# A change to a kernel

A Trainium2 kernel in raw Bass. Each change is traced through the code before it is run; then its result is given, and at the end why.

## The inputs

From the reference program:

~~~python
kernel_name = 'mk_sandwich_d1_jaxref_r8_67650f'
_drawn_inputs = setup_inputs
def setup_inputs(seed: int=0):
    np.random.seed(seed)
    _w = jnp.asarray
    def _L0_attn_setup():
        import jax, jax.numpy as jnp
        import numpy as np
        B, T, C = (4, 512, 256)
        key = jax.random.key(seed)
        k0, k1, k2, k3 = jax.random.split(key, 4)
        s = 0.02
        x = jax.random.normal(k0, (B, T, C), jnp.float32)
        W_act = jax.random.normal(k1, (C, 2 * C), jnp.float32) * s
        W_val = jax.random.normal(k2, (C, C), jnp.float32) * s
        W_rec = jax.random.normal(k3, (C, 2 * C), jnp.float32) * s
        return {'x': x, 'W_act': W_act, 'W_val': W_val, 'W_rec': W_rec}
    _L0_attn_in = _L0_attn_setup()
    def _L0_ffn_setup():
        import jax, jax.numpy as jnp
        import numpy as np
        B, S, H = (2, 64, 256)
        E, I, K = (64, 176, 6)
        NS = 2
        SH_I = I * NS
        key = jax.random.key(seed)
        ks = jax.random.split(key, 6)
        s = 0.02
        return {'hidden_states': jax.random.normal(ks[0], (B, S, H), jnp.float32), 'gate_w': jax.random.normal(ks[1], (E, H), jnp.float32) * s, 'experts_w1': jax.random.normal(ks[2], (E, I, H), jnp.float32) * s, 'experts_w2': jax.random.normal(ks[3], (E, H, I), jnp.float32) * s, 'shared_gate_up': jax.random.normal(ks[4], (2 * SH_I, H), jnp.float32) * s, 'shared_down': jax.random.normal(ks[5], (H, SH_I), jnp.float32) * s}
    _L0_ffn_in = _L0_ffn_setup()
    _d = {'L0_attn_x': _L0_attn_in['x'], 'L0_attn_W_act': _L0_attn_in['W_act'], 'L0_attn_W_val': _L0_attn_in['W_val'], 'L0_attn_W_rec': _L0_attn_in['W_rec'], 'L0_ffn_gate_w': _L0_ffn_in['gate_w'], 'L0_ffn_experts_w1': _L0_ffn_in['experts_w1'], 'L0_ffn_experts_w2': _L0_ffn_in['experts_w2'], 'L0_ffn_shared_gate_up': _L0_ffn_in['shared_gate_up'], 'L0_ffn_shared_down': _L0_ffn_in['shared_down']}
    _x0 = _d['L0_attn_x']
    _d['L0_attn_x'] = jax.random.normal(jax.random.fold_in(jax.random.key(seed), 1), (2, 512, 256), dtype=_x0.dtype)
    del _x0
    return _d
def setup_inputs(seed=0):
    import zlib
    import numpy as np
    out = dict(_drawn_inputs(seed))
    spreads = {}
    factors = {}
    for name, (base, spread) in spreads.items():
        noise = np.random.default_rng([zlib.crc32(name.encode()), seed]).standard_normal(out[name].shape)
        drawn = base * np.exp(spread * noise) if base else spread * noise
        out[name] = jnp.asarray(drawn.astype(out[name].dtype))
    for name, factor in factors.items():
        out[name] = (out[name] * factor).astype(out[name].dtype)
    return out
~~~

## The kernel

This version passes the check below. Parts that the changes do not touch are left out, as marked.

~~~python
from contextlib import ExitStack
import concourse.bass as bass
from concourse import mybir
F32 = mybir.dt.float32
BF16 = mybir.dt.bfloat16
I32 = mybir.dt.int32
U32 = mybir.dt.uint32
U16 = mybir.dt.uint16
ALU = mybir.AluOpType
ACT = mybir.ActivationFunctionType
AX = mybir.AxisListType
P = 128
EPS = 1e-5
TOPK = 6
EXTRA = 2
RING = 8
SPAN = 1024
def moe_block(nc, x, w_act, w_rec, w_val, gate, pairs, w12, w2b, sgu, sd_a, sd_b, out):
    NTOK, C = x.shape
    NT = NTOK // P
    B = 2
    T = NTOK // B
    TB = T // P
    KC = C // P
    E = gate.shape[2]
    I = (w12.shape[2] - C) // KC
    IR = I - P
    HALF = 64
    PK = 2 * P + HALF + IR
    PW2 = KC * PK
    PW = pairs.shape[2]
    IS = sgu.shape[2] // 2
# ... lines 33 to 39 stand in the diff
    assert NT == 8 and KC == 2 and B == 2 and E % 2 == 0 and 0 < IR <= HALF and len(SC) == 3
    assert NTOK <= SPAN and PW == PW2 + 3 * C
    x_slots = nc.dram_tensor("x_slots", [E * SPAN + 2 * EXTRA * P, W], F32).ap()
    y_rows = nc.dram_tensor("y_rows", [YTRASH + (8 + EXTRA) * P, C], F32).ap()
    with ExitStack() as ctx:
        def sb(name, shape, dt=F32):
            return ctx.enter_context(nc.sbuf_tensor(name, shape, dt))
        def sem(name):
            return ctx.enter_context(nc.semaphore(name))
        bank = [ctx.enter_context(nc.psum_tensor(f"bank{i}", [P, 512], F32)) for i in range(8)]
        ident = sb("ident", [P, P])
        tri = sb("tri", [P, P], BF16)
        ones = sb("ones", [P, P], BF16)
        expert8 = sb("expert8", [P, TB, E], BF16)
# ... lines 54 to 66 left out
        x_sb = sb("x_sb", [P, NT, C])
        work = sb("work", [P, NT, C])
        work2 = sb("work2", [P, NT, C])
        early = sb("early", [P, 8 * W])
# ... lines 71 to 91 stand in the diff
        prob, cw = (r4_flat[:, NT * E * n:NT * E * (n + 1)].rearrange("p (c e) -> p c e", c=NT) for n in range(2))
        xz = r4_flat[:, 2 * NT * E:2 * NT * E + EXTRA * W].rearrange("p (n w) -> p n w", n=EXTRA)
        x2nT = sb("x2nT", [P, KC, NTOK])
        stats = sb("stats", [P, NT, 6])
# ... lines 96 to 100 left out
        nt0 = sb("nt0", [P, NT])
# ... lines 102 to 107 left out
        topk = sb("topk", [P, NT, 8])
# ... lines 109 to 111 left out
        wk = sb("wk", [P, NT, TOPK])
# ... lines 113 to 115 left out
        upto = sb("upto", [P, E])
        before = sb("before", [P, E])
        ext_no = sb("ext_no", [P, EXTRA, E])
        ext_e = sb("ext_e", [P, EXTRA, E])
        ext_a, ext_b, ext_m, ext_h = (attw[:, at:at + EXTRA * E].rearrange("p (n e) -> p n e", n=EXTRA)
                                      for at in range(12 * P, 16 * P, EXTRA * E))
        ext_s = sb("ext_s", [P, 3, EXTRA])
        ext_i = sb("ext_i", [P, 2 * EXTRA + 1], I32)
        ext_v = sb("ext_v", [P, EXTRA])
        ext_r = sb("ext_r", [P, EXTRA], U32)
        spare_no = sb("spare_no", [P, EXTRA])
# ... lines 127 to 134 left out
        lg_b, rank_b, count_b = bank[4], bank[5], bank[7]
        x_b, h_b, y_b = (bank[5], bank[7]), bank[0:2], (bank[2], bank[3], bank[4], bank[6])
# ... lines 137 to 148 left out
        norm_act = sem("norm_act")
# ... lines 150 to 181 left out
        count_ps = sem("count_ps")
        count_read = sem("count_read")
# ... lines 184 to 187 left out
        sent_first = [[sem(f"sent_first{u}_{p}") for p in range(3)] for u in range(2)]
        sent = [[sem(f"sent{k}_{p}") for p in range(2)] for k in range(TOPK)]
        token_done = sem("token_done")
# ... lines 191 to 195 left out
        dn_cp = sem("dn_cp")
        xg_in = [sem(f"xg_in{j}") for j in range(8)]
        w_ld = [sem(f"w_ld{j}") for j in range(2 * RING)]
        w_ext = [sem(f"w_ext{n}") for n in range(EXTRA)]
        ext_fill = sem("ext_fill")
        xz_in = [sem(f"xz_in{n}") for n in range(EXTRA)]
        tx_ps = sem("tx_ps")
        xT_done = sem("xT_done")
        h_ps = sem("h_ps")
        h_done = sem("h_done")
# ... lines 206 to 218 stand in the diff
        o_h = sem("o_h")
        o_y_ps = sem("o_y_ps")
        o_y = sem("o_y")
        def scattered(s):
            return 16 * (s // 8 + 1)
        UNIT = (range(0, TB), range(TB, TB + 2), range(TB + 2, NT))
        def is_extra(s):
# ... lines 226 to 231 stand in the diff
            return 16 * (1 + (q >= 2 * RING))
        QUADS = (2, 26)
        LATE = 4
        EXTRA_AT = 18
        in_loop = (*range(RING, RING + LATE), *range(2 * RING, E // 2))
        assert LATE * PW >= 5 * B * T
        UP = (1, 2, 4, 8)
        assert T % (2 * UP[-1]) == 0
        def parts(scratch, n):
            return tuple(scratch[:, k, 0:2 * n].rearrange("p (m n) -> p m n", m=2) for k in range(2))
        def factors(b, first, end, dist, scratch):
            n = (end - 1 - first) // (2 * dist) + 1
            return (Z[:, :, b, first:end:2 * dist], Z[:, :, b, first - dist:end - dist:2 * dist],
                    parts(scratch, n))
        CUT = 13 * T // 16
        def in_work(c):
            return work[:, c, :]
        def in_x(c):
            return x_sb[:, c, :]
        def in_sum(c):
            return sum_b[c // 2][:, C * (c % 2):C * (c % 2) + C]
        def in_row(c):
            return rows[:, c, 0:C]
        block = ctx.enter_context(nc.Block())
        @block.sync
        def _(sp):
            xt = x.rearrange("(c p) d -> p c d", p=P)
            for k in range(4):
                sp.dma_start(x_sb[:, 2 * k:2 * k + 2, :], xt[:, 2 * k:2 * k + 2, :]).then_inc(x_in[k], 16)
# ... lines 261 to 268 left out
            slots = x_slots[0:E * SPAN].rearrange("(e r) w -> r e w", r=SPAN)[0:P]
            sp.dma_start(x_slots[E * SPAN:E * SPAN + EXTRA * P].rearrange("(n r) w -> r n w", r=P), empty_rows[:, 0:EXTRA, :]
# ... lines 271 to 273 left out
            yr = y_rows[0:YTRASH].rearrange("(k p c) d -> p k c d", k=TOPK, c=NT)
            def load_pair(q):
                sp.dma_start(w_all[:, home(q), :], pairs[q]).then_inc(w_ld[home(q)], 16)
            def load_rows(s):
                sp.dma_start(xg[:, s % 8, :], x_slots[SPAN * s:SPAN * s + P, :]).then_inc(xg_in[s % 8], 16)
            for q in (*range(RING), *range(RING + LATE, 2 * RING)):
                load_pair(q)
            for p in range(3):
                sp.wait_ge(sent_first[0][p], 16 * TOPK * TB // 3)
                sp.wait_ge(sent_first[1][p], 16 * TOPK * 2 // 3)
            for s in range(8):
                if s < TOPK:
                    for p in range(2):
                        sp.wait_ge(sent[TOPK - 1 - s][p], 16)
                load_rows(s)
            def extra_rows(n):
                sp.wait_ge(ext_fill, 16 * EXTRA)
                r = sp.value_load(ext_i[0:1, EXTRA + n:EXTRA + n + 1], min_val=0, max_val=E * SPAN + (EXTRA - 1) * P)
                sp.dma_start(xz[:, n, :], x_slots[bass.ds(r, P), :]).then_inc(xz_in[n], 16)
            def extra_expert(n):
                return sp.value_load(ext_i[0:1, n:n + 1], min_val=0, max_val=E - 1)
            def extra_first(n, e):
                by_k = w12[bass.ds(e, 1)].rearrange("e p n -> p (e n)")[:, 0:KC * I].rearrange("p (k i) -> p k i", k=KC)
# ... lines 297 to 299 left out
            def extra_second(n, e):
                one = w12[bass.ds(e, 1)].rearrange("e p n -> p (e n)")
                sp.dma_start(wx[:, PW2 + C * n:PW2 + C * n + C], one[:, KC * I:KC * I + C]).then_inc(w_ext[n], 16)
# ... lines 303 to 309 stand in the diff
                        extra_rows(n)
                    elif s == EXTRA_AT + 8 * n + 2:
                        e = extra_expert(n)
# ... lines 313 to 315 left out
                n = 2 * ((s - LATE) // 5) + ((s - LATE) % 5 == 2)
                if s >= LATE and (s - LATE) % 5 in (0, 2) and n < len(in_loop):
                    q = in_loop[n]
# ... lines 319 to 324 stand in the diff
                    sp.wait_ge(scat[s % 8], scattered(s))
                for k in range(TOPK):
                    sp.dma_start(yr[:, k], zeros[:].unsqueeze(1).to_broadcast([P, NT, C])).then_inc(y_zero, 16)
                sp.wait_ge(y_zero, 16 * TOPK)
                with sp.Fori(0, E) as e:
# ... lines 330 to 347 stand in the diff
        def _(pool):
            pool.memset(ident[:], 0.0).then_inc(consts, 1)
            pool.wait_ge(consts, 1)
            pool.affine_select(out=ident[:], in_=ident[:], compare_op=ALU.not_equal, fill=1.0, base=0,
# ... lines 352 to 355 left out
            pool.memset(ones[:], 1.0).then_inc(consts, 1)
            pool.wait_ge(consts, 6)
            pool.affine_select(out=tri[:], in_=ones[:], compare_op=ALU.is_gt, fill=0.0, base=0,
# ... lines 359 to 366 left out
            pool.iota(spare_no[:], [[P, EXTRA]], base=E * SPAN, channel_multiplier=0,
                      allow_small_or_imprecise_dtypes=True).then_inc(consts, 1)
            pool.iota(turn_no[:, 0:TB], [[TOPK * NTOK + 1, TB]], base=TOPK * NTOK, channel_multiplier=NT,
                      allow_small_or_imprecise_dtypes=True).then_inc(consts, 1)
            pool.iota(turn_no[:, TB:NT], [[2, 2], [TOPK * NTOK + 1, 2]], base=TOPK * NTOK + TB, channel_multiplier=NT,
                      allow_small_or_imprecise_dtypes=True).then_inc(consts, 1)
            pool.memset(below[:, :, E:E + 2], 2e38).then_inc(consts, 1)
            pool.iota(expert8[:], [[0, TB], [SPAN // P, E]], base=0, channel_multiplier=0,
                      allow_small_or_imprecise_dtypes=True).then_inc(consts, 1)
            pool.iota(ext_no[:], [[1, EXTRA], [0, E]], base=0, channel_multiplier=0,
                      allow_small_or_imprecise_dtypes=True).then_inc(consts, 1)
            pool.iota(ext_e[:], [[0, EXTRA], [1, E]], base=0, channel_multiplier=0,
                      allow_small_or_imprecise_dtypes=True).then_inc(consts, 1)
            steps = [0]
            def mark(ins):
                steps[0] += 1
                ins.then_inc(pool_chain, 1)
            def link(ins):
                mark(ins)
                pool.wait_ge(pool_chain, steps[0])
            def scale(b, t0):
# ... lines 388 to 395 left out
                link(pool.tensor_tensor(Z[:, :, b, t0:], Z[:, :, b, t0:],
                                        inv[:, b:b + 1, t0:].to_broadcast([P, 2, T - t0]), ALU.mult))
            def level(b, first, dist):
                hi, lo, (pr, pi) = factors(b, first, T, dist, prod_pool)
                n = hi.shape[2]
                mark(pool.tensor_tensor(pr, lo[:, 0:1].to_broadcast([P, 2, n]), hi, ALU.mult))
                link(pool.tensor_tensor(pi, lo[:, 1:2].to_broadcast([P, 2, n]), hi[:, ::-1], ALU.mult))
                mark(pool.tensor_tensor(hi[:, 0], pr[:, 0], pi[:, 0], ALU.subtract))
# ... lines 404 to 410 left out
            def send(u):
                pool.wait_ge(slot_done, u + 1)
                wide = len(UNIT[u])
                for n in range(TOPK * wide):
                    k, c = TOPK - 1 - n // wide, UNIT[u][n % wide]
                    if n >= 3 and u < 2:
                        pool.wait_ge(sent_first[u][n % 3], 16 * (n // 3))
                    if n >= 3 and u == 2:
                        pool.wait_ge(sent[TOPK - 1 - (n - 3) // 2][(n - 3) % 2], 16)
                    pool.indirect_dma_start(x_slots, bass.IndirectOffsetOnAxis(
                        ap=slot_i[:, c, k:k + 1], axis=0), rows[:, c, :], None
# ... lines 422 to 426 left out
            for s in range(NB):
                if s == 4:
# ... lines 429 to 431 left out
                    pool.iota(xz[:, :, C:W].bitcast(U16), [[P, EXTRA], [0, E]], base=YTRASH + 8 * P, channel_multiplier=1
                              ).then_inc(pos_done, 1)
                    pool.wait_ge(pos_done, 2)
                    for n in range(EXTRA):
                        pool.indirect_dma_start(x_slots, bass.IndirectOffsetOnAxis(
                            ap=ext_r[:, n:n + 1], axis=0), xz[:, n, :], None).then_inc(ext_fill, 16)
                pool.wait_ge(y_done, s + 1)
# ... lines 439 to 444 stand in the diff
                act.wait_ge(var_done, q + 1)
                act.activation(rs0[:, c0:c0 + n], ve[:, c0:c0 + n], ACT.Abs_reciprocal_sqrt).then_inc(rs_act, 1)
            def normalise(q, dst, src, c0, first=2, n=TB):
                act.wait_ge(rstd_done, q + 1)
                act.wait_ge(shift_done, q + 1)
                for c in range(c0 + first, c0 + n):
                    act.activation(dst(c), src(c), ACT.Identity, bias=shift[:, c:c + 1],
                                   scale=rstd[:, c:c + 1]).then_inc(norm_act, 1)
# ... lines 453 to 474 left out
            def gate_silu(n):
                rows = SC[n % 3][1]
# ... lines 477 to 479 left out
                act.activation(gsil[0:rows, n % 2, :], bank[2 * (n % 2)][0:rows, :], ACT.Silu).then_inc(gu_sil, 1)
            def copy_down(k):
                act.wait_ge(dn_ps, k + 1)
                act.activation(work[:, 2 * k:2 * k + 2, :], dn_b[k][:].rearrange("p (c d) -> p c d", c=2),
                               ACT.Copy).then_inc(dn_cp, 1)
            def turned(u):
                first, n, w = UNIT[u][0], len(UNIT[u]), P * (UNIT[u][0] % TB)
# ... lines 487 to 492 left out
            for k in range(KC):
                act.wait_ge(xnT_ps, k + 1)
                act.activation(xnT[:, k, 0, 1:T + 1], bank[k][:], ACT.Copy).then_inc(xnT_act, 1)
# ... lines 496 to 500 left out
            act.activation(xnT[:, 1, 1, 1:T + 1], bank[3][:], ACT.Copy).then_inc(xnT_act, 1)
# ... lines 502 to 533 left out
            for t in range(NP):
# ... lines 535 to 542 left out
                for s in (2 * t, 2 * t + 1):
                    if E // 2 <= s < E // 2 + LOW * NT:
                        c, k = divmod(s - E // 2, LOW)
                        act.wait_ge(wk_done, 1)
                        act.activation(diag[:, c, k, :], ident[:], ACT.Copy, scale=wk[:, c, k:k + 1]).then_inc(diag_done, 1)
            act.wait_ge(ext_done, 1)
            with act.If(act.value_load(ext_i[0:1, 2 * EXTRA:2 * EXTRA + 1], min_val=0, max_val=1)):
                act.wait_ge(y_ps, NP)
                with act.Fori(0, E * NT) as n:
                    act.wait_ge(o_h_ps, n + 1)
                    act.activation(hT[:, 0, 0:P], h_b[0][:, 0:P], ACT.Silu).then_inc(o_h, 1)
                    act.activation(hT_r[0:IR, 0, :], h_b[0][0:IR, P:2 * P], ACT.Silu).then_inc(o_h, 1)
# ... lines 555 to 558 left out
        def _(pe):
            WARM = 30
            def turn(b, src, dst):
                for k in range(KC):
                    for j in range(TB):
                        mm = pe.transpose(dst[k][:, P * j:P * j + P], src(TB * b + j)[:, P * k:P * k + P], ident[:])
                    yield mm
            def turn_unit(u):
                first, b = UNIT[u][0], UNIT[u][0] // TB
                for k in range(KC):
                    for c in UNIT[u]:
                        mm = pe.transpose(x2T_b[b][k][:, P * (c % TB):P * (c % TB) + P], in_row(c)[:, P * k:P * k + P],
                                          ident[:])
                    mm.then_inc(x2T_ps, 1)
            def product_z(b):
                for m in range(2):
                    for k in range(2 * KC):
                        late = k // KC
                        mm = pe.matmul(bank[4 + 2 * b + m][:], wact_sb[:, k, m, :], xnT[:, k % KC, b, late:late + T],
                                       start=(k == 0), stop=(k == 2 * KC - 1))
                    mm.then_inc(z_ps, 1)
            def product_r(c):
                b, j = c // TB, c % TB
                for k in range(2 * KC):
                    at = P * j + k // KC
                    mm = pe.matmul(bank[c // 2][:, C * (c % 2):C * (c % 2) + C], xnT[:, k % KC, b, at:at + P],
                                   wrec_sb[:, k, :], start=(k == 0), stop=(k == 2 * KC - 1))
                if c % 2:
                    mm.then_inc(r_ps, 1)
            def product_v(k):
                for c in (2 * k, 2 * k + 1):
                    b = c // TB
                    for m in range(2):
                        mm = pe.matmul(bank[4 + c // 2][:, C * (c % 2):C * (c % 2) + C],
                                       Z[:, m, b, P * (c % TB):P * (c % TB) + P], wval_sb[:, m, :],
                                       start=(m == 0), stop=(m == 1))
                mm.then_inc(v_ps, 1)
            def logits(u):
                for c in UNIT[u]:
                    for k in range(KC):
                        mm = pe.matmul(bank[4][:, E * c:E * c + E], x2nT[:, k, P * c:P * c + P], gate_sb[:, k, :],
                                       start=(k == 0), stop=(k == KC - 1))
                mm.then_inc(lg_ps, 1)
            def down(k):
                for c in (2 * k, 2 * k + 1):
                    for j, (_, rows) in enumerate(SC):
                        w = sda_sb[:, j, :] if j < 2 else sdb_sb[:]
                        mm = pe.matmul(dn_b[k][:, C * (c % 2):C * (c % 2) + C],
                                       hidT[0:rows, j, P * c:P * c + P], w, start=(j == 0), stop=(j == 2))
                mm.then_inc(dn_ps, 1)
            def gate_up(n, gs=(0, 1)):
                half, (at, rows) = n // 3, SC[n % 3]
# ... lines 611 to 614 left out
                for g in gs:
                    for k in range(KC):
                        mm = pe.matmul(bank[2 * (n % 2) + g][0:rows, :], sgu_sb[:, k, IS * g + at:IS * g + at + rows],
                                       x2nT[:, k, T * half:T * half + T], start=(k == 0), stop=(k == KC - 1))
                if g == 1:
                    mm.then_inc(gu_ps, 1)
            def rank(u):
# ... lines 622 to 625 left out
                for t in range(1, z):
                    c0 = max(a, t)
                    pe.matmul(rank_b[:, E * c0:E * z], ones[:], mask[:, c0 - t:z - t, :].rearrange("p c e -> p (c e)"),
                              start=False, stop=False)
# ... lines 630 to 639 stand in the diff
            pe.wait_ge(consts, 8)
            for _ in range(WARM):
                pe.transpose(bank[7][:, 0:P], ident[:], ident[:])
            pe.wait_ge(norm_dve, 2)
            pe.wait_ge(norm_act, 2)
            for mm in turn(0, in_work, bank[0:2]):
                mm.then_inc(xnT_ps, 1)
# ... lines 647 to 650 left out
            pe.wait_ge(norm_act, 4)
            for mm in turn(1, in_work, bank[2:4]):
                mm.then_inc(xnT_ps, 1)
# ... lines 654 to 669 left out
            pe.wait_ge(norm_act, 8)
# ... lines 671 to 691 left out
            pe.wait_ge(norm_act, 10)
# ... lines 693 to 698 left out
            pe.wait_ge(norm_act, 12)
# ... lines 700 to 718 left out
            pe.wait_ge(dn_cp, 1)
            down(2)
            pe.wait_ge(dn_cp, 2)
# ... lines 722 to 738 left out
            def rest(t):
                w = weights(2 * t)
                for k in range(KC):
                    for i in range(2):
                        r, n = HALF * i, (HALF, IR)[i]
                        at = PK * k + 2 * P + r
                        mm = pe.matmul(h_b[t % 2][r:r + n, 2 * P:3 * P], w[:, at:at + n],
                                       xT[:, t % 4, i, k, :], start=(k == 0), stop=(k == KC - 1))
                mm.then_inc(h_ps, 1)
            def output(*ts):
# ... lines 749 to 756 left out
                for t in ts:
                    for i in range(2):
                        mm = pe.matmul(y_b[2 * (t % 2) + i][:, 0:C], hT[:, t % 4, P * i:P * i + P],
                                       weights(2 * t)[:, PW2 + C * i:PW2 + C * i + C], start=False, stop=True)
                    mm.then_inc(y_ps, 1)
            def turn_rows(t):
                if t >= 2:
                    pe.wait_ge(xT_done, t - 1)
                for i in range(2):
                    s = 2 * t + i
                    if is_extra(s):
                        pe.wait_ge(xz_in[s - X0], 16)
                    else:
                        pe.wait_ge(xg_in[expert(s) % 8], 16 * (expert(s) // 8 + 1))
                    src = xz[:, s - X0, :] if is_extra(s) else xg[:, expert(s) % 8, :]
                    for k in range(KC):
                        at = C * i + P * k
                        mm = pe.transpose(x_b[t % 2][:, at:at + P], src[:, P * k:P * k + P], ident[:])
                mm.then_inc(tx_ps, 1)
            pe.wait_ge(rank_read, 3)
            pe.wait_ge(count_read, 1)
            pe.wait_ge(dn_cp, 4)
# ... lines 779 to 797 left out
            for t in range(QUADS[1], NP):
                if t > QUADS[1] and t + 1 < NP:
# ... lines 800 to 802 left out
                if t == QUADS[1]:
                    output(t - 2, t - 1)
                else:
# ... lines 806 to 812 stand in the diff
                pe.matmul(h_b[0][:], ident[:], x2nT[:, 0, 0:T], start=True, stop=True)
            pe.wait_ge(ext_done, 1)
            with pe.If(pe.value_load(ext_i[0:1, 2 * EXTRA:2 * EXTRA + 1], min_val=0, max_val=1)):
                with pe.Fori(0, E) as e:
                    pe.wait_ge(o_ld, 32 * e + 32)
                    for c in range(NT):
                        for k in range(KC):
                            pe.matmul(h_b[0][:, 0:P], ow12[:, I * k:I * k + P], x2nT[:, k, P * c:P * c + P],
                                      start=(k == 0), stop=(k == KC - 1))
                        for k in range(KC):
                            mm = pe.matmul(h_b[0][0:IR, P:2 * P], ow12[:, I * k + P:I * k + I],
                                           x2nT[:, k, P * c:P * c + P], start=(k == 0), stop=(k == KC - 1))
                        mm.then_inc(o_h_ps, 1)
                        pe.wait_ge(o_h, 2 * NT * e + 2 * c + 2)
                        pe.wait_ge(o_y, NT * e + c + 1)
                        pe.matmul(y_b[0][:, 0:C], hT[:, 0, 0:P], ow12[:, KC * I:KC * I + C], start=True, stop=False)
                        pe.matmul(y_b[0][:, 0:C], hT_r[0:IR, 0, :], ow2b, start=False, stop=True).then_inc(o_y_ps, 1)
# ... lines 830 to 850 stand in the diff
            count = [0]
            def mark(ins):
                count[0] += 1
                ins.then_inc(d, 1)
            def settle():
                dve.wait_ge(d, count[0])
            def link(ins):
                mark(ins)
                settle()
            def stats_of(src, cs):
                for c in cs:
                    mark(dve.bn_stats(stats[:, c, :], src(c)))
                settle()
                for c in cs:
                    mark(dve.bn_aggr(mv[:, c, :], stats[:, c, :]))
            def variances(c0, n=TB):
                settle()
                cs = slice(c0, c0 + n)
                dve.tensor_scalar(ve[:, cs], mv[:, cs, 1], EPS, None, ALU.add).then_inc(var_done, 1)
            def sharpen(q, c0, n=TB):
                cs = slice(c0, c0 + n)
                dve.wait_ge(rs_act, q + 1)
                link(dve.scalar_tensor_tensor(nt0[:, cs], rs0[:, cs], -0.5, rs0[:, cs], ALU.mult, ALU.mult))
                link(dve.tensor_tensor(nt1[:, cs], nt0[:, cs], ve[:, cs], ALU.mult))
                dve.scalar_tensor_tensor(rstd[:, cs], nt1[:, cs], 1.5, rs0[:, cs], ALU.add, ALU.mult
                                         ).then_inc(rstd_done, 1)
                dve.wait_ge(rstd_done, q + 1)
                dve.scalar_tensor_tensor(shift[:, cs], mv[:, cs, 0], -1.0, rstd[:, cs], ALU.mult, ALU.mult
# ... lines 879 to 883 left out
            for b in range(B):
# ... lines 885 to 887 left out
                variances(TB * b)
                sharpen(b, TB * b)
                normalise(b, in_work, in_x, TB * b)
            dve.wait_ge(xnT_ps, 3)
            dve.tensor_copy(xnT[:, 0, 1, 1:T + 1], bank[2][:]).then_inc(xnT_dve, 1)
# ... lines 893 to 911 left out
            def gate_up(n):
                half, rows = n // 3, SC[n % 3][1]
                dve.wait_ge(gu_sil, n + 1)
                dve.tensor_tensor(hidT[0:rows, n % 3, T * half:T * half + T], gsil[0:rows, n % 2, :],
                                  bank[2 * (n % 2) + 1][0:rows, :], ALU.mult).then_inc(gu_mul, 1)
# ... lines 917 to 940 left out
            def added(k):
                cs = slice(2 * k, 2 * k + 2)
                dve.wait_ge(norm_dve, 5 + 2 * k)
                dve.wait_ge(norm_act, 5 + 2 * k)
                link(dve.tensor_tensor(x_sb[:, cs, :], x_sb[:, cs, :], work[:, cs, :], ALU.add))
                stats_of(in_x, (2 * k, 2 * k + 1))
            def columns(u):
                first, n, w = UNIT[u][0], len(UNIT[u]), P * (UNIT[u][0] % TB)
                dve.wait_ge(x2T_ps, 2 * u + 1)
                dve.tensor_copy(x2nT[:, 0, P * first:P * (first + n)], x2T_b[first // TB][0][:, w:w + P * n]
# ... lines 951 to 953 left out
            def choose(h):
                cs = UNIT[h]
                at = slice(cs[0], cs[-1] + 1)
# ... lines 957 to 960 left out
                for c in cs:
                    mark(dve.max(top8[:, c, :], below[:, c, :]))
                settle()
                for c in cs:
                    mark(dve.match_replace(left[:, c, :], top8[:, c, :], below[:, c, :], 3e38))
                settle()
                dve.tensor_scalar(mask[:, at, :], left[:, at, 0:E], 2.5e38, None, ALU.is_gt).then_inc(mask_done, 1)
                dve.wait_ge(mask_done, h + 1)
                link(dve.tensor_tensor_scan(prob[:, at, :].rearrange("p c e -> p (c e)"),
                                            mask[:, at, :].rearrange("p c e -> p (c e)"), zeros[:, 0:E * len(cs)],
                                            0.0, ALU.add, ALU.add))
                mark(dve.scalar_tensor_tensor(rows[:, at, C:W].bitcast(U16), prob[:, at, :], -float(NTOK),
                                              turn_no[:, at].unsqueeze(2).to_broadcast([P, len(cs), E]), ALU.mult, ALU.add))
            def place(h):
                cs = UNIT[h]
                at = slice(cs[0], cs[-1] + 1)
# ... lines 977 to 980 left out
                dve.wait_ge(rank_read, h + 1)
                for c in cs:
                    mark(dve.max(topk[:, c, :], key[:, c, :]))
# ... lines 984 to 989 stand in the diff
                if n == 0:
                    dve.wait_ge(lg_exp, 1)
                    link(dve.tensor_tensor(cw, prob, mask[:], ALU.mult))
                elif n == 1:
                    link(dve.tensor_reduce(wsum[:], cw, AX.X, ALU.add))
                elif n == 2:
                    link(dve.reciprocal(wnorm[:], wsum[:]))
                elif n == 3:
                    link(dve.tensor_tensor(cw, cw, wnorm[:].unsqueeze(2).to_broadcast(every), ALU.mult))
                elif n % 3 == 1:
                    link(dve.tensor_tensor(prob, key[:], topk[:, :, k:k + 1].to_broadcast(every), ALU.is_equal))
                elif n % 3 == 2:
                    link(dve.tensor_tensor(prob, prob, cw, ALU.mult))
                elif k < TOPK - 1:
                    link(dve.tensor_reduce(wk[:, :, k], prob, AX.X, ALU.add))
                else:
                    dve.tensor_reduce(wk[:, :, k], prob, AX.X, ALU.add).then_inc(wk_done, 1)
            shape = [P, EXTRA, E]
            before_b, upto_b = before[:].unsqueeze(1).to_broadcast(shape), upto[:].unsqueeze(1).to_broadcast(shape)
            count_all = total[:].unsqueeze(1).to_broadcast(shape)
            def count_blocks():
                dve.wait_ge(count_ps, 1)
                dve.tensor_copy(total[:], count_b[:, 0:E]).then_inc(count_read, 1)
                dve.wait_ge(count_read, 1)
                link(dve.tensor_scalar(full_i[:], total[:], float(P - 1), None, ALU.add))
                link(dve.tensor_scalar(full_i[:], full_i[:], 7, None, ALU.arith_shift_right))
# ... lines 1016 to 1021 stand in the diff
                link(dve.scalar_tensor_tensor(ext_m, ext_no[:], 1.0, before_b, ALU.add, ALU.subtract))
                link(dve.tensor_tensor(ext_a, ext_a, ext_b, ALU.mult))
                link(dve.tensor_tensor(ext_b, ext_a, ext_e[:], ALU.mult))
                link(dve.tensor_reduce(ext_s[:, 0, :], ext_b, AX.X, ALU.add))
                mark(dve.tensor_tensor(ext_h, ext_e[:], ext_s[:, 0, :].unsqueeze(2).to_broadcast(shape), ALU.is_equal))
                link(dve.scalar_tensor_tensor(ext_b, ext_e[:], float(SPAN // P), ext_m, ALU.mult, ALU.add))
                link(dve.scalar_tensor_tensor(ext_b, ext_b, -float(E * SPAN // P), ext_no[:], ALU.add, ALU.subtract))
                link(dve.tensor_tensor(ext_b, ext_a, ext_b, ALU.mult))
                link(dve.tensor_reduce(ext_s[:, 1, :], ext_b, AX.X, ALU.add))
                link(dve.scalar_tensor_tensor(ext_b, ext_m, -float(P), count_all, ALU.mult, ALU.add))
                link(dve.tensor_tensor(ext_b, ext_a, ext_b, ALU.mult))
                link(dve.tensor_reduce(ext_s[:, 2, :], ext_b, AX.X, ALU.add))
                mark(dve.tensor_copy(ext_i[:, 0:EXTRA], ext_s[:, 0, :]))
                link(dve.scalar_tensor_tensor(ext_s[:, 1, :], ext_s[:, 1, :], float(P), spare_no[:], ALU.mult, ALU.add))
                mark(dve.tensor_copy(ext_i[:, EXTRA:2 * EXTRA], ext_s[:, 1, :]))
                link(dve.tensor_scalar(ext_v[:], ext_s[:, 2, :], row_no[:, 0:1], None, ALU.is_le))
                link(dve.scalar_tensor_tensor(ext_s[:, 1, :], ext_s[:, 1, :], -float(EXTRA * P), spare_no[:],
                                              ALU.add, ALU.subtract))
# ... lines 1040 to 1046 stand in the diff
            running_max(0)
            dve.tensor_scalar(Z[:, :, 0, CUT:], Z[:, :, 0, CUT:], 1.0, None, ALU.add).then_inc(z_plus, 1)
            dve.wait_ge(inv_act, 1)
            dve.wait_ge(pk, 1)
# ... lines 1051 to 1054 left out
            for m in range(2):
                mark(dve.scalar_tensor_tensor(Z[:, m, 0, 0:CUT], Z[:, m, 0, 0:CUT], 1.0, v, ALU.add, ALU.mult))
            settle()
# ... lines 1058 to 1061 left out
            for dist in UP[::-1]:
                level(0, 3 * dist - 1, T, dist)
            dve.tensor_copy(nt0[:, 0:1], nt0[:, 0:1]).then_inc(kv_done, 1)
# ... lines 1065 to 1074 left out
            mark(dve.scalar_tensor_tensor(Z[:, 0, 1, :], Z[:, 0, 1, :], 1.0, v, ALU.add, ALU.mult))
            choose(0)
            mark(dve.scalar_tensor_tensor(Z[:, 1, 1, :], Z[:, 1, 1, :], 1.0, v, ALU.add, ALU.mult))
            settle()
            place(0)
            for dist in UP:
                level(1, 2 * dist - 1, T, dist)
            scan_blocks(1)
            dve.tensor_copy(nt0[:, 0:1], nt0[:, 0:1]).then_inc(scan_mid, 1)
            level(1, 3 * UP[-1] - 1, T, UP[-1])
            for dist in UP[-2::-1]:
                level(1, 3 * dist - 1, T, dist)
            dve.tensor_copy(nt0[:, 0:1], nt0[:, 0:1]).then_inc(kv_done, 1)
# ... lines 1088 to 1109 left out
            normalise(7, in_row, in_x, 6, 1)
            choose(1)
            columns(2)
            place(1)
# ... lines 1114 to 1119 stand in the diff
            gate_up(3)
            dve.wait_ge(consts, 18)
            count_blocks()
            find_extra()
            gate_up(4)
            gate_up(5)
            def take_rows(t):
# ... lines 1127 to 1131 left out
                if is_extra(s):
                    link(dve.tensor_tensor(ext_h, ext_h, xz[:, :, C:W].bitcast(U16), ALU.mult))
                    link(dve.tensor_reduce(ext_s[:, 2, :], ext_h, AX.X, ALU.add))
                    dve.tensor_copy(token_i[:, s % 32:s % 32 + 2], ext_s[:, 2, :]).then_inc(token_done, 1)
                else:
                    at = 2 * (W * (expert(s) % 8) + C) + expert(s)
                    dve.tensor_copy(token_i[:, s % 32:s % 32 + 2], early[:].bitcast(U16)[:, at:at + 2 * W + 2:2 * W + 1]
                                    ).then_inc(token_done, 1)
            def take_output(t):
                dve.wait_ge(y_ps, t + 1)
                for s in (2 * t, 2 * t + 1):
# ... lines 1143 to 1148 stand in the diff
            take_rows(2)
            take_rows(3)
            take_output(1)
            for a in range(*QUADS, 2):
                take_rows(a + 2)
                take_rows(a + 3)
                for n in range(2 * a - 8, min(2 * a - 4, 4 + 3 * TOPK)):
# ... lines 1156 to 1160 left out
            for t in range(QUADS[1], NP):
                if t > QUADS[1] and t + 1 < NP:
                    take_rows(t + 1)
# ... lines 1164 to 1204 stand in the diff
    import concourse.bacc as bacc
    from concourse.bass_utils import run_bass_kernel_spmd
    x = np.asarray(L0_attn_x)
    bx, tx, C = x.shape
    KC = C // P
    E, I, _ = L0_ffn_experts_w1.shape
    IS = L0_ffn_shared_down.shape[1]
    def by_k(w):
        w = np.asarray(w)
        return w.T.reshape(w.shape[1] // P, P, w.shape[0]).transpose(1, 0, 2)
    w_act = by_k(L0_attn_W_act).reshape(P, 2 * KC, C // 2, 2).transpose(0, 1, 3, 2)
    w_val = np.asarray(L0_attn_W_val).T.reshape(C // 2, 2, C)
    w1 = np.asarray(L0_ffn_experts_w1).transpose(0, 2, 1).reshape(E, KC, P, I).transpose(0, 2, 1, 3)
    w2 = np.asarray(L0_ffn_experts_w2).transpose(0, 2, 1)
    sd = np.asarray(L0_ffn_shared_down).T
    IR, HALF = I - P, 64
# ... lines 1221 to 1223 left out
    first = np.concatenate([by_pair[..., 0, 0:P], by_pair[..., 1, 0:P], rest], axis=3).reshape(E // 2, P, -1)
    tail = np.zeros((E // 2, P, C), np.float32)
    tail[:, 0:IR], tail[:, HALF:HALF + IR] = w2[0::2, P:], w2[1::2, P:]
    arrays = {
# ... lines 1228 to 1232 left out
        "pairs": np.concatenate([first, w2[0::2, 0:P], w2[1::2, 0:P], tail], axis=2),
# ... lines 1234 to 1246 left out
~~~

## The check

Each version is built for the chip and then run in the instruction-level simulator with its race detector on. The run must end, and the outputs must be finite and agree with the reference within bounds. A version can fail by a data race, a semaphore race, a deadlock, NaN or inf, wrong values, a read of memory that it has not written, or a refusal by the build. The simulator fills memory that was never written with NaN and refuses most reads of bytes that still belong to an earlier tile. The race detector takes semaphore waits and drains, with what follows from them, as order. Queue order serves between TensorE's matmuls and transposes, except in the row-tile case below; on another engine it does not order a compute instruction's write after an earlier compute instruction's read, whatever the distance. It also counts as data races, when nothing orders them, two engines on one PSUM bank and 32-partition quadrant, reads included; two matmuls from different row tiles of one tiling mode into one bank and quadrant; and two Pool instructions in which different Q7 cores both read or both write the same 16 partitions, the cores being counted from each operand's start partition. A wait on an engine's compute instruction covers its earlier compute instructions. Most reads of SBUF or PSUM bytes last written under another tensor's name are refused, padding included.

## Change 1, to the kernel above

~~~diff
--- before.py
+++ after.py
@@ -33,7 +33,7 @@
     SC = [(0, P), (P, P), (2 * P, IS - 2 * P)]
     NB = E + EXTRA
     NP = NB // 2
-    X0 = E - 8
+    X0 = E - 20
     W = C + E // 2
     YTRASH = TOPK * NTOK
     assert EXTRA == 2 and X0 % 2 == 0
@@ -71,21 +71,23 @@
         xnT = early[:, 0:KC * B * (T + 1)].rearrange("p (k b t) -> p k b t", k=KC, b=B)
         xg = early[:].rearrange("p (n w) -> p n w", n=8)
         zbuf = sb("zbuf", [P, 2 * B * T])
+        late = sb("late", [P, 2, NT], BF16)
+        late_no = sb("late_no", [P, 1])
         Z = zbuf[:].rearrange("p (m b t) -> p m b t", m=2, b=B)
         yS = zbuf[:].rearrange("p (n d) -> p n d", n=8)
         rows = sb("rows", [P, NT, W])
+        part = rows[:].rearrange("p n w -> p (n w)")[:, 0:NT * C].rearrange("p (c d) -> p c d", c=NT)
         w_all = sb("w_all", [P, 2 * RING, PW])
         w_flat = w_all[:].rearrange("p j w -> p (j w)")
-        LOW = TOPK // 2
-        ya = [w_flat[:, NT * C * n:NT * C * (n + 1)].rearrange("p (c d) -> p c d", c=NT) for n in range(TOPK)]
-        yb = w_flat[:, 0:2 * NT * C].rearrange("p (k c d) -> p k c d", k=2, c=NT)
+        LOW = 2
+        ya = [w_flat[:, NT * C * n:NT * C * (n + 1)].rearrange("p (c d) -> p c d", c=NT) for n in range(TOPK)][::-1]
         def scan_part(n, k):
             at = RING * PW + B * T * n
             return w_flat[:, at:at + B * T].rearrange("p (k t) -> p k t", k=k)
         mag2, inv, peak = (scan_part(n, B) for n in range(3))
         prod, prod_pool = (scan_part(n, 2) for n in (3, 4))
         hidT = sb("hidT", [P, 3, NTOK])
-        diag = hidT[:].rearrange("p a t -> p (a t)").rearrange("p (c k t) -> p c k t", c=NT, k=LOW)
+        diag = hidT[:].rearrange("p a t -> p (a t)")[:, 0:NT * LOW * P].rearrange("p (c k t) -> p c k t", c=NT, k=LOW)
         empty_rows = hidT[:].rearrange("p a t -> p (a t)")[:, 0:8 * W].rearrange("p (n w) -> p n w", n=8)
         r4 = sb("r4", [P, NT, C])
         r4_flat = r4[:].rearrange("p c d -> p (c d)")
@@ -206,13 +208,15 @@
         y_ps = sem("y_ps")
         y_done = sem("y_done")
         scat = [sem(f"scat{j}") for j in range(8)]
-        ya_in = {k: sem(f"ya_in{k}") for k in range(2, TOPK)}
+        ya_in = {k: sem(f"ya_in{k}") for k in range(1, TOPK)}
         yb_in = [sem(f"yb_in{p}") for p in range(4)]
+        late_done = sem("late_done")
         wk_done = sem("wk_done")
         diag_done = sem("diag_done")
         high_done = sem("high_done")
         sum_ps = sem("sum_ps")
         fin_dve = sem("fin_dve")
+        fin_pool = sem("fin_pool")
         out_done = sem("out_done")
         o_ld = sem("o_ld")
         o_h_ps = sem("o_h_ps")
@@ -226,6 +230,11 @@
             return X0 <= s < X0 + EXTRA
         def expert(s):
             return s if s < X0 else s - EXTRA
+        def position(e):
+            return e if e < X0 else e + EXTRA
+        EARLY = (E - 11, E - 7)
+        def complete(k):
+            return position(EARLY[TOPK - 1 - k] if k >= 4 else E - 1 - k)
         def home(q):
             return q % (2 * RING)
         def loaded(q):
@@ -303,7 +312,7 @@
                 sp.dma_start(wx[HALF * n:HALF * n + IR, PW2 + 2 * C:PW],
                              w2b[bass.ds(e, 1)].rearrange("e p n -> p (e n)")).then_inc(w_ext[n], 16)
             for s in range(E - 8):
-                sp.wait_ge(token_done, s // 2 + 1)
+                sp.wait_ge(token_done, position(s) // 2 + 1)
                 load_rows(s + 8)
                 for n in range(EXTRA):
                     if s == EXTRA_AT + 8 * n:
@@ -319,6 +328,13 @@
                     if q >= 2 * RING:
                         sp.wait_ge(y_ps, q - 2 * RING + 1)
                     load_pair(q)
+            def landed(first, k):
+                for s in range(first, complete(k) + 1):
+                    sp.wait_ge(scat[s % 8], scattered(s))
+            landed(complete(5) - 7, 5)
+            sp.dma_start(ya[5], yr[:, 5]).then_inc(ya_in[5], 16)
+            landed(complete(5) + 1, 4)
+            sp.dma_start(ya[4], yr[:, 4]).then_inc(ya_in[4], 16)
             with sp.If(sp.value_load(ext_i[0:1, 2 * EXTRA:2 * EXTRA + 1], min_val=0, max_val=1)):
                 sp.wait_ge(y_ps, NP)
                 for s in range(NB - 8, NB):
@@ -330,18 +346,18 @@
                     sp.wait_ge(o_y, e * NT + 1)
                     sp.dma_start(ow12, w12[bass.ds(e, 1)].rearrange("e p n -> p (e n)")).then_inc(o_ld, 16)
                     sp.dma_start(ow2b, w2b[bass.ds(e, 1)].rearrange("e p n -> p (e n)")).then_inc(o_ld, 16)
-            for s in range(NB - TOPK - 8, NB - TOPK):
-                sp.wait_ge(scat[s % 8], scattered(s))
-            for k in range(TOPK)[::-1]:
-                s = NB - 1 - k
-                sp.wait_ge(scat[s % 8], scattered(s))
-                if k >= 2:
-                    sp.dma_start(ya[k], yr[:, k]).then_inc(ya_in[k], 16)
+            for k in (3, 2, 1):
+                landed(complete(k + 1) + 1, k)
+                sp.dma_start(ya[k], yr[:, k]).then_inc(ya_in[k], 16)
+            landed(complete(1) + 1, 0)
             for p in range(4):
-                sp.dma_start(yb[:, :, 2 * p:2 * p + 2, :], yr[:, 0:2, 2 * p:2 * p + 2, :]).then_inc(yb_in[p], 16)
+                sp.dma_start(ya[0][:, 2 * p:2 * p + 2, :], yr[:, 0, 2 * p:2 * p + 2, :]).then_inc(yb_in[p], 16)
             outv = out.rearrange("(c p) d -> p c d", p=P)
             for k in range(4):
-                sp.wait_ge(fin_dve, k + 1)
+                if k < 3:
+                    sp.wait_ge(fin_pool, k + 1)
+                else:
+                    sp.wait_ge(fin_dve, 1)
                 sp.dma_start(outv[:, 2 * k:2 * k + 2, :], work[:, 2 * k:2 * k + 2, :]).then_inc(out_done, 16)
             sp.wait_ge(out_done, 64)
         @block.gpsimd
@@ -439,6 +455,10 @@
                 pool.wait_ge(token_done, s // 2 + 1)
                 pool.indirect_dma_start(y_rows, bass.IndirectOffsetOnAxis(ap=token_i[:, s % 32:s % 32 + 1].bitcast(U32), axis=0),
                                         yS[:, s % 8, :], None).then_inc(scat[s % 8], 16)
+            for p in range(3):
+                cs = slice(2 * p, 2 * p + 2)
+                pool.wait_ge(norm_act, 14 + 2 * p)
+                pool.tensor_tensor(work[:, cs, :], work[:, cs, :], x_sb[:, cs, :], ALU.add).then_inc(fin_pool, 1)
         @block.scalar
         def _(act):
             def first_rsqrt(q, c0, n=TB):
@@ -630,10 +650,12 @@
                 pe.matmul(rank_b[:, E * a:E * z], ones[:], expert8[:, 0:z - a, :].rearrange("p c e -> p (c e)"),
                           start=False, stop=True).then_inc(rank_ps, 1)
             def counts():
+                pe.wait_ge(late_done, 1)
+                pe.matmul(count_b[:, E:E + 2 * NT], ones[:], late[:].rearrange("p k c -> p (k c)"), start=True, stop=True)
                 for t in range(NT):
                     mm = pe.matmul(count_b[:, 0:E], ones[:], mask[:, t, :], start=(t == 0), stop=(t == NT - 1))
                 mm.then_inc(count_ps, 1)
-            KEEP = 10
+            KEEP = 9
             def keep_warm(b, n):
                 for _ in range(n):
                     pe.matmul(b[:], ident[:], attw[:, 0:2 * C], start=True, stop=True)
@@ -806,7 +828,7 @@
                     output(t - 1)
             output(NP - 1)
             def add_rows(k, c, rows):
-                return pe.matmul(in_sum(c), diag[:, c, k, :], rows, start=(k == 2 and c % 2 == 0),
+                return pe.matmul(in_sum(c), diag[:, c, k, :], rows, start=(k == 1 and c % 2 == 0),
                                  stop=(k == 0 and c == 1))
             pe.wait_ge(h_done, 2 * NP)
             for _ in range(KEEP):
@@ -830,21 +852,17 @@
             pe.wait_ge(diag_done, LOW * NT)
             pe.wait_ge(xT_done, NP)
             pe.wait_ge(y_done, NB)
-            pe.wait_ge(ya_in[LOW], 16)
-            for _ in range(KEEP // 2):
-                pe.matmul(h_b[0][:], ident[:], x2nT[:, 0, 0:T], start=True, stop=True)
-            pe.wait_ge(ya_in[2], 16)
+            pe.wait_ge(ya_in[1], 16)
             for c in range(NT):
-                add_rows(2, c, ya[2][:, c, :])
+                add_rows(1, c, ya[1][:, c, :])
             for p in range(4):
                 pe.wait_ge(yb_in[p], 16)
                 for c in (2 * p, 2 * p + 1):
-                    for k in (1, 0):
-                        mm = add_rows(k, c, yb[:, k, c, :])
+                    mm = add_rows(0, c, ya[0][:, c, :])
                 if p:
                     pe.wait_ge(high_done, 1)
-                    pe.matmul(in_sum(2 * p), ident[:], work[:, 2 * p, :], start=False, stop=False)
-                    mm = pe.matmul(in_sum(2 * p + 1), ident[:], work[:, 2 * p + 1, :], start=False, stop=True)
+                    pe.matmul(in_sum(2 * p), ident[:], part[:, 2 * p, :], start=False, stop=False)
+                    mm = pe.matmul(in_sum(2 * p + 1), ident[:], part[:, 2 * p + 1, :], start=False, stop=True)
                 mm.then_inc(sum_ps, 1)
         @block.vector
         def _(dve):
@@ -984,6 +1002,11 @@
                 settle()
                 dve.tensor_scalar(slot_i[:, at, 0:TOPK], topk[:, at, 0:TOPK], -1.0, None, ALU.add
                                   ).then_inc(slot_done, 1)
+            def find_late():
+                mark(dve.tensor_scalar(late[:, 0, :], topk[:, :, 5], float(SPAN * (EARLY[0] + 1)), None, ALU.is_gt))
+                settle()
+                dve.tensor_scalar(late[:, 1, :], topk[:, :, 4], float(SPAN * (EARLY[1] + 1)), None, ALU.is_gt
+                                  ).then_inc(late_done, 1)
             def weigh(n):
                 every = [P, NT, E]
                 k = (n - 4) // 3
@@ -1016,6 +1039,8 @@
                 link(dve.tensor_scalar(full[:], full_i[:], -1.0, 0.0, ALU.add, ALU.max))
                 link(dve.tensor_tensor_scan(upto[:], full[:], zeros[:, 0:E], 0.0, ALU.add, ALU.add))
                 link(dve.tensor_tensor(before[:], upto[:], full[:], ALU.subtract))
+                link(dve.tensor_reduce(late_no[:], count_b[:, E:E + 2 * NT], AX.X, ALU.add))
+                link(dve.scalar_tensor_tensor(late_no[:], late_no[:], float(EXTRA + 1), upto[:, E - 1:E], ALU.mult, ALU.add))
             def find_extra():
                 mark(dve.tensor_tensor(ext_a, before_b, ext_no[:], ALU.is_le))
                 mark(dve.tensor_tensor(ext_b, upto_b, ext_no[:], ALU.is_gt))
@@ -1040,7 +1065,7 @@
                 link(dve.tensor_tensor(ext_s[:, 1, :], ext_s[:, 1, :], ext_v[:], ALU.mult))
                 link(dve.tensor_scalar(ext_s[:, 1, :], ext_s[:, 1, :], row_no[:, 0:1], float(EXTRA * P), ALU.add, ALU.add))
                 link(dve.tensor_tensor(ext_r[:], ext_s[:, 1, :], spare_no[:], ALU.add))
-                link(dve.tensor_scalar(ext_i[:, 2 * EXTRA:], upto[:, E - 1:E], float(EXTRA), None, ALU.is_gt))
+                link(dve.tensor_scalar(ext_i[:, 2 * EXTRA:], late_no[:], float(EXTRA), None, ALU.is_gt))
                 dve.tensor_copy(nt0[:, 0:1], ext_s[:, 0, 0:1]).then_inc(ext_done, 1)
             dve.wait_ge(z_sq, 2)
             dve.tensor_tensor(mag2[:, 0, :], sq[:, 0, 0, :], sq[:, 1, 0, :], ALU.add).then_inc(mag_done, 1)
@@ -1114,6 +1139,7 @@
             choose(2)
             gate_up(1)
             place(2)
+            find_late()
             gate_up(2)
             dve.tensor_tensor(prob, below[:, :, 0:E], top8[:, :, 2:3].to_broadcast([P, NT, E]), ALU.subtract
                               ).then_inc(lg_sub, 1)
@@ -1143,6 +1169,15 @@
                     if s >= 8:
                         dve.wait_ge(scat[s % 8], scattered(s - 8))
                     dve.tensor_copy(yS[:, s % 8, :], y_b[s % 4][:, 0:C]).then_inc(y_done, 1)
+            def add_high(k, cs):
+                if k == 5:
+                    dve.wait_ge(dn_cp, 4)
+                    dve.wait_ge(wk_done, 1)
+                dve.wait_ge(ya_in[k], 16)
+                for c in cs:
+                    mark(dve.scalar_tensor_tensor(part[:, c, :], ya[k][:, c, :], wk[:, c, k:k + 1],
+                                                  work[:, c, :] if k == 5 else part[:, c, :], ALU.mult, ALU.add))
+                settle()
             take_rows(0)
             take_rows(1)
             take_output(0)
@@ -1164,41 +1199,34 @@
                 if t == QUADS[1]:
                     take_output(t - 2)
                 take_output(t - 1)
+                if t >= NP - 2:
+                    add_high(5, range(TB * (t - NP + 2), TB * (t - NP + 3)))
             take_output(NP - 1)
+            add_high(4, range(NT))
             with dve.If(dve.value_load(ext_i[0:1, 2 * EXTRA:2 * EXTRA + 1], min_val=0, max_val=1)):
                 dve.wait_ge(dn_cp, 4)
-                dve.tensor_copy(nt0[:, 0:1], nt0[:, 0:1]).then_inc(o_y, 1)
+                dve.tensor_copy(part, work[:]).then_inc(o_y, 1)
                 with dve.Fori(0, E) as e:
                     dve.wait_ge(o_y, e * NT + 1)
                     for c in range(NT):
                         dve.wait_ge(o_y_ps, e * NT + c + 1)
-                        dve.scalar_tensor_tensor(work[:, c, :], y_b[0][:, 0:C], cw[:, c, bass.ds(e, 1)],
-                                                 work[:, c, :], ALU.mult, ALU.add).then_inc(o_y, 1)
+                        dve.scalar_tensor_tensor(part[:, c, :], y_b[0][:, 0:C], cw[:, c, bass.ds(e, 1)],
+                                                 part[:, c, :], ALU.mult, ALU.add).then_inc(o_y, 1)
                 dve.wait_ge(o_y, E * NT + 1)
-            def final_add(p):
-                cs = slice(2 * p, 2 * p + 2)
-                dve.wait_ge(norm_act, 14 + 2 * p)
-                dve.tensor_tensor(work[:, cs, :], work[:, cs, :], x_sb[:, cs, :], ALU.add).then_inc(fin_dve, 1)
-            dve.wait_ge(dn_cp, 4)
-            dve.wait_ge(wk_done, 1)
-            for k in range(LOW, TOPK)[::-1]:
-                dve.wait_ge(ya_in[k], 16)
-                for c in range(NT):
-                    mark(dve.scalar_tensor_tensor(work[:, c, :], ya[k][:, c, :], wk[:, c, k:k + 1], work[:, c, :],
-                                                  ALU.mult, ALU.add))
-                settle()
+            for k in (3, 2):
+                add_high(k, range(NT))
             dve.tensor_copy(nt0[:, 0:1], nt0[:, 0:1]).then_inc(high_done, 1)
             for p in range(4):
                 dve.wait_ge(sum_ps, p + 1)
                 if p == 0:
                     link(dve.tensor_tensor(work[:, 0:2, :], sum_b[0][:].rearrange("p (c d) -> p c d", c=2),
-                                           work[:, 0:2, :], ALU.add))
+                                           part[:, 0:2, :], ALU.add))
                 stats_of(in_sum if p else in_work, (2 * p, 2 * p + 1))
                 variances(2 * p, 2)
-                if p:
-                    final_add(p - 1)
                 sharpen(8 + p, 2 * p, 2)
-            final_add(3)
+            dve.wait_ge(norm_act, 20)
+            dve.tensor_tensor(work[:, NT - 2:NT, :], work[:, NT - 2:NT, :], x_sb[:, NT - 2:NT, :], ALU.add
+                              ).then_inc(fin_dve, 1)
 def kernel(L0_attn_x, L0_attn_W_act, L0_attn_W_val, L0_attn_W_rec, L0_ffn_gate_w, L0_ffn_experts_w1,
            L0_ffn_experts_w2, L0_ffn_shared_gate_up, L0_ffn_shared_down):
     import numpy as np
~~~

### Trace

1. The diff in order.
 - `X0` goes from 56 to 44. With E = 64, NB = 66 and NP = 33, the extra blocks move to positions 44 and 45, pair 22.
 - New tensors are `late` (bf16, [P,2,8]) and `late_no`. `part` is a view of `rows`. `LOW` becomes 2, `ya` is reversed, `yb` goes, and `diag` shrinks.
 - Semaphores: `ya_in[1]`, `late_done` and `fin_pool` are added.
 - New helpers are `position`, `EARLY` = (53, 57) and `complete`. SP's token wait uses `position(s)`.
 - SP loads `ya[5]` and `ya[4]` before the If, and `ya[3..0]` after it. The output waits change.
 - Pool gets three final adds.
 - PE: `counts` adds a matmul, KEEP is 9, and the last sums use k = 1, 0 and `part`.
 - DVE: `find_late`, `late_no`, the flag, `add_high`, the fallback into `part`, and the final add.

2. Do the row loads survive the new X0? `load_rows(s + 8)` reuses the slot of expert s. For s = 0 the wait is `token_done` >= 1. For s = 43 it is 22. For s = 44, position 46 gives 24, which is `take_rows(23)`, the reader of experts 44 and 45. For s = 55, position 57 gives 29. Pair 23 needs experts 44 and 45, issued at s = 36 and 37 on `token_done` >= 19, before any dependence on pair 23. No cycle, and each wait names the right reader.

3. Are the weights in time? `in_loop` has 20 entries. Index 10 (q = 22) falls at s = 29, and index 19 (q = 31) at s = 51 with `y_ps` >= 16. Pairs 0..15 keep their positions, so `q - 2 * RING + 1` still counts right. The extra rows and weights start at s = 18..28 or soon after, well before pair 22.

4. Pair 22 now falls inside `range(*QUADS, 2)`, at a = 20 for rows and a = 22 for products. `turn_rows`, `take_rows` and `output` are written by position, with `is_extra` and `weights(2 * t)`. The quad bodies (lines 779 to 797, and ACT's) and `weights` are left out, so whether they wait on `w_ext` there is not visible.

5. `complete`: k = 5 gives position(53) = 55, and k = 4 gives 59. Then k = 3, 2, 1, 0 give 62, 63, 64, 65. `landed(48, 5)` waits for positions 48..55. `scat[7]` must reach `scattered(55)` = 112, which includes every earlier use of that slot. The next ranges are 56..59, 60..62, 63, 64 and 65, with no gap. A later increment cannot fill an earlier count, because `take_output` waits `scattered(s - 8)` before the reuse.

6. Can a k = 5 row be written after its early load? Only if a token's smallest expert exceeds 53. Keys reach at most 1024·53 + 1024 = 55296 = `SPAN * 54` for expert 53, so `is_gt` marks exactly experts 54 and up. The k = 4 limit, 59392, works alike. Random choice of six from 64 makes either case about 0.003 to 0.005 likely over 1024 tokens. Overflow blocks at 44 and 45 precede position 55, so they are covered too.

7. New flag: `late_no` = 3·count + `upto`, compared with 2. One late token triggers the fallback, and zero leaves the old test. In the fallback `part` is reset from `work`, discarding `ya[5]` and `ya[4]`, and rows 3..0 come from zeroed memory.

8. `counts` on PE: the late matmul writes bank 7 columns 64..79, then the mask group starts at column 0. The Trainium skill's PSUM page says the first-matmul flag clears bits over the bank but keeps the data, so the 16 columns remain readable. Both operands are bf16 in SBUF. `late_done` follows `settle()`, so both halves are written.

9. Could `pe.wait_ge(late_done, 1)` deadlock? `find_late` follows `place(2)`, which needs `rank_read` 3, and DVE's `gate_up(1)`, which needs PE's. `count_ps` is awaited only after DVE's `gate_up(3)`. The call site of `counts()` is left out. If it follows `rank(2)` and PE's second gate product, there is no cycle; the printed lines show none.

10. The reduce of `count_b[:, E:E + 2 * NT]` comes after `count_read` has been raised. Does PE overwrite bank 7 first? `pe.wait_ge(count_read, 1)` alone would not stop `turn_rows(1)` from writing `x_b[1]` = bank 7. The following `pe.wait_ge(dn_cp, 4)` does: `down(3)` reads `hidT` for c = 6, 7, including the piece that DVE's `gate_up(5)` writes after `count_blocks`. That multiplication's completion covers the reduce, and `dn_cp` 4 carries it on. The row transposes come after this wait.

11. `part` overwrites `rows`: 8·256 = 2048 of 2304 floats. Were the scatters finished reading? SP waits all `sent_first` (128 and 64) and all `sent[k][p]` before the first loads are complete through s = 5. Those loads lead to the PE transposes and DVE's later outputs. PE's `turn_unit` reads are older still. `part` is first written from `work`, `ya[5]` and `wk`, with `dn_cp` 4 and `wk_done` waited.

12. `ya[5]` takes floats 0..2047, homes 0 and 1 (PW = 1504), last holding q = 16, 17. `ya[4]` reaches home 2, and `ya[0]` ends at 12288, in home 8, q = 24 at pair 25. Position 55 landed implies `y_ps` 28, so every such weight read is over.

13. `add_high(5)` at t = 31 takes c = 0..3, and at t = 32 c = 4..7. It waits for `ya_in[5]`, needing only `take_output(27)`. By t = 31, `take_rows(32)` and `take_output(30)` have been issued. `add_high(4)` follows output 32 and needs position 59. Neither wait closes a circle.

14. PE sums: `diag` for s = 32..47 gives 16 increments, matching `LOW * NT`. For k = 1 the start falls on even c, and odd c finds cleared bits and overwrites. k = 0 accumulates, then `part` enters after `high_done`. For p = 0, DVE adds `part`. All six experts and the shared part are counted once.

15. Removed `final_add` waits: `sharpen` works on separate columns and still waits `rs_act`. Pool waits `norm_act` 14, 16 and 18, then adds two SBUF tensors, legal there. PE no longer reads `work`, so ACT's writes meet no PE reader. SP waits `fin_pool` 1, 2, 3 and then `fin_dve` 1. The last DVE add waits `norm_act` 20.

16. Space grows by some tens of bytes per partition.

17. The printed lines give no certain fault. The riskiest new access is the bank 7 reduce after `count_read`, closed by `pe.wait_ge(dn_cp, 4)`. What remains open is hidden: where `counts()` is called, which would show as a deadlock, and whether the quad path handles pair 22. The forecast is a pass.

Verdict before the run: it passes the check (chance of passing: 80 in 100).

### Result

The version passed the check. It also gave the right result on a Trainium2 chip.

## Why change 1 passed

A near version failed with a data race:

~~~text
PsumBankConflict: PSUM bank conflict (core 0): DVE READ(bank7) and the earlier PE WRITE(bank7) both use PSUM bank 7, partitions 0-31, and nothing orders them: the earlier instruction is PE instruction #197 and engine DVE is only synchronized with PE instructions through #196.
Prior Instruction I-1635 :  PE Matmult wait:S[late_done]>=1 out=[dt.float32@bank7_set+64:[[512, 128], [1, 16]]] in=[dt.bfloat16@late_set:[[16, 128], [1, 16]], dt.bfloat16@ones_set:[[128, 128], [1, 128]]] start_tensor_calc=True stop_tensor_calc=True tile_size=(128, 128) tile_position=(0, 0)  update:S[late_ps]++1
[cut]
~~~

From that version to this one:

~~~diff
--- before.py
+++ after.py
@@ -212,5 +212,4 @@
         yb_in = [sem(f"yb_in{p}") for p in range(4)]
         late_done = sem("late_done")
-        late_ps = sem("late_ps")
         wk_done = sem("wk_done")
         diag_done = sem("diag_done")
@@ -652,10 +651,9 @@
                           start=False, stop=True).then_inc(rank_ps, 1)
             def counts():
+                pe.wait_ge(late_done, 1)
+                pe.matmul(count_b[:, E:E + 2 * NT], ones[:], late[:].rearrange("p k c -> p (k c)"), start=True, stop=True)
                 for t in range(NT):
                     mm = pe.matmul(count_b[:, 0:E], ones[:], mask[:, t, :], start=(t == 0), stop=(t == NT - 1))
                 mm.then_inc(count_ps, 1)
-                pe.wait_ge(late_done, 1)
-                pe.matmul(count_b[:, E:E + 2 * NT], ones[:], late[:].rearrange("p k c -> p (k c)"), start=True, stop=True
-                          ).then_inc(late_ps, 1)
             KEEP = 9
             def keep_warm(b, n):
@@ -1042,5 +1040,4 @@
                 link(dve.tensor_tensor_scan(upto[:], full[:], zeros[:, 0:E], 0.0, ALU.add, ALU.add))
                 link(dve.tensor_tensor(before[:], upto[:], full[:], ALU.subtract))
-                dve.wait_ge(late_ps, 1)
                 link(dve.tensor_reduce(late_no[:], count_b[:, E:E + 2 * NT], AX.X, ALU.add))
                 link(dve.scalar_tensor_tensor(late_no[:], late_no[:], float(EXTRA + 1), upto[:, E - 1:E], ALU.mult, ALU.add))
~~~

The place most easily broken is the added late matmul in `counts()`. It writes columns 64 to 79 of bank 7, the bank whose columns 0 to 63 DVE reads into `total`.

In the near version the mask group raised `count_ps` first, and the late matmul followed with its own `late_ps`. DVE's `dve.wait_ge(count_ps, 1)` released `dve.tensor_copy(total[:], count_b[:, 0:E])`, while `dve.wait_ge(late_ps, 1)` stood only before the later reduce. The message says DVE was ordered with PE only through #196, and that #197, the matmul waiting on `late_done`, writes bank 7 at +64. It does not name the DVE instruction; the `tensor_copy` is the likely one. Disjoint columns do not help: the message and the Trainium skill's PSUM page both guard by bank and quadrant.

The passing version issues the late matmul before the mask group. `mm.then_inc(count_ps, 1)` on the last mask matmul then covers it, so one wait orders both DVE reads after all these writes. The new order also needs columns 64 to 79 to survive `start=(t == 0)`. By the same page, the first matmul clears written-bits over the bank and keeps the data. The reduce reads those columns, and no mask matmul writes them.

The trace in hindsight. The forecast was right. Step 8 came nearest: it saw the late matmul ahead of the mask group and the data kept. It never said that `count_ps` on the last mask matmul orders both DVE reads after it. Steps 10 and 17 put the main risk at a later PE overwrite of bank 7; the near version failed earlier, on DVE's read against the late matmul.

Step 15 is false in "PE no longer reads `work`": `turn(0, in_work, bank[0:2])` and `turn(1, in_work, bank[2:4])` still do. Only the last sums stopped.

Step 9 (the place of `counts()`) and steps 3 and 4 (weights and quad path for pair 22) rested on left-out lines. The result settles both doubts for this input. No printed run shows the fallback of step 7 being taken: not run.

To carry over. When a matmul is added to a PSUM bank and quadrant that another engine reads after a semaphore, check that the increment which releases the first read of that bank, in any columns, is on the new matmul, on a later PE compute instruction or behind a later PE drain, or that PE waits for every read released by an earlier increment to finish before it issues the new matmul. If it is placed before an accumulation group, check also that the group writes none of its columns.
